# A change to a kernel

A Trainium2 kernel in Tile for eight cores. Each change is traced through the code before it is run; then its result is given, and at the end why.

## The inputs

From the reference program:

~~~python
kernel_name = 'mk_recurrent_d1_jaxref_r8_65c235'
~~~

The reference program's inputs, by name, type and shape, before any split over the cores:

~~~text
L0_attn_X: bfloat16 [8, 256, 256]
L0_attn_ln_w: bfloat16 [256]
L0_attn_ln_b: bfloat16 [256]
L0_attn_W_in: bfloat16 [256, 768]
L0_attn_b_in: bfloat16 [768]
L0_attn_W_out: bfloat16 [256, 256]
L0_attn_b_out: bfloat16 [256]
L0_ffn_gate_weight: bfloat16 [8, 256]
L0_ffn_gate_up_proj: bfloat16 [8, 1024, 256]
L0_ffn_down_proj: bfloat16 [8, 256, 512]
~~~

## The kernel

This version passes the check below.

~~~python
import numpy as np
import ml_dtypes
import concourse.bass as bass
from concourse import mybir
BF = mybir.dt.bfloat16
F32 = mybir.dt.float32
ALU = mybir.AluOpType
ACTF = mybir.ActivationFunctionType
AX = ("core_a", "core_b", "hbm")
S = 256
D = 256
I = 512
E = 8
CB = 16
N0, N1 = 32, 64
NSLOT = N0 + N1
PIECES = (32, 32, 16, 16)
QUARTER = 64
EARLY = 32
LN_EPS = 1e-5
def input_shard_spec():
    return {"L0_attn_X": (AX, None, None)}
def _tables():
    bf = ml_dtypes.bfloat16
    rot = D // 2
    inv = 1.0 / 10000.0 ** (np.arange(0, rot, 2, dtype=np.float32) / rot)
    fr = np.repeat(np.arange(S, dtype=np.float32)[:, None] * inv[None, :], 2, axis=-1)
    cos, sin = np.cos(fr), np.sin(fr)
    sgn = np.tile(np.array([-1.0, 1.0], np.float32), rot // 2)
    sins = sin * sgn[None, :]
    c2 = np.concatenate([cos[:128], cos[128:], sins[:128], sins[128:], cos.T, sins.T], axis=1).astype(bf)
    return c2
def kernel(tc, ins, outs):
    nc = tc.nc
    out = outs[0]
    X = ins["L0_attn_X"]
    c2d = nc.inline_tensor(_tables(), name="c2tab")
    with (
        tc.sbuf_pool(name="sb", bufs=1) as sb,
        tc.sbuf_pool(name="wk", bufs=3) as wk,
        tc.psum_pool(name="psg", bufs=4) as psg,
        tc.psum_pool(name="psd", bufs=2) as psd,
        tc.psum_pool(name="psf", bufs=2) as psf,
        tc.manual_schedule(),
    ):
        def T(shape, dt, name):
            return sb.tile(shape, dt, name=name)
        def G(name):
            return psg.tile([128, 512], F32, tag="g", name=name)
        def Dn(name):
            return psd.tile([128, 512], F32, tag="d", name=name)
        def F(name):
            return psf.tile([128, 512], F32, tag="f", name=name)
        mm = nc.tensor.matmul
        V, Sc, Po = nc.vector, nc.scalar, nc.gpsimd
        x = T([128, 2, D], BF, "x")
        c2 = T([128, 1024], BF, "c2")
        gwr = T([E, D], BF, "gwr")
        gu = T([128, 8, D], BF, "gu")
        dp = T([128, 2, I], BF, "dp")
        win = T([128, 2, 3 * D], BF, "win")
        wout = T([128, 2, D], BF, "wout")
        row = T([1, 5 * D], BF, "row")
        bkb = T([128, D], BF, "bkb")
        bob = T([128, D], BF, "bob")
        xr = [T([128, E, 2, n], BF, f"xr{i}") for i, n in enumerate((N0, N1))]
        yr = [T([128, n // CB, D], BF, f"yr{i}") for i, n in enumerate(PIECES)]
        every = T([16, 8, 1], F32, "every")
        og = [T([128, 8, D], BF, f"og{h}") for h in range(2)]
        b_in = ins["L0_attn_b_in"]
        gu_in, dp_in = ins["L0_ffn_gate_up_proj"], ins["L0_ffn_down_proj"]
        nc.sync.dma_start(out=x[:], in_=X[0].rearrange("(t p) d -> p t d", p=128))
        pida = nc.scalar.partition_id()
        nc.scalar.dma_start(out=gu[:], in_=gu_in[bass.ds(pida, 1)].rearrange("o (k p) h -> p (o k) h", p=128))
        nc.sync.dma_start(out=gwr[:], in_=ins["L0_ffn_gate_weight"][:, :])
        nc.sync.dma_start(out=row[:, 0:768], in_=b_in[None, :])
        nc.sync.dma_start(out=win[:], in_=ins["L0_attn_W_in"].rearrange("(k p) o -> p k o", p=128))
        pid = nc.sync.partition_id()
        nc.sync.dma_start(out=dp[:], in_=dp_in[bass.ds(pid, 1)].rearrange("o (k p) i -> p (o k) i", p=128))
        nc.sync.dma_start(out=bkb[:], in_=b_in[None, 256:512].broadcast_to([128, D]))
        nc.sync.dma_start(out=c2[:], in_=c2d[:])
        idx = T([128, 128], BF, "idx")
        ident_ = T([128, 128], BF, "ident")
        stri_ = T([128, 128], BF, "stri")
        stlo = T([128, 128], BF, "stlo")
        iota = T([128, NSLOT, E], BF, "iota")
        ones = T([128, 128], BF, "ones")
        nones = T([128, 128], BF, "nones")
        mhalf = T([128, 4], F32, "mhalf")
        warm = T([128, 512], BF, "warm")
        dum = T([128, 1], F32, "dum")
        V.memset(warm[:], 0.0)
        V.memset(dum[:], 0.0)
        Po.iota(idx[:], [[1, 128]], base=0, channel_multiplier=-1, allow_small_or_imprecise_dtypes=True)
        nc.gpsimd.dma_start(out=row[:, 768:1024], in_=ins["L0_attn_ln_w"][None, :])
        nc.gpsimd.dma_start(out=row[:, 1024:1280], in_=ins["L0_attn_ln_b"][None, :])
        Po.iota(iota[:], [[1, NSLOT], [0, E]], base=-256, channel_multiplier=0, allow_small_or_imprecise_dtypes=True)
        V.memset(nones[:], -1.0)
        V.memset(ones[:], 1.0)
        V.memset(mhalf[:], -0.5)
        lim = T([128, 2], BF, "lim")
        V.memset(lim[:], float(NSLOT - 256))
        for n in range(2):
            V.memset(lim[128 - (n + 1) * EARLY:128 - n * EARLY, 1:2], float(sum(PIECES[0:n + 2]) - 256))
        for n in range(2):
            V.memset(lim[n * QUARTER:(n + 1) * QUARTER, 0:1], float(sum(PIECES[0:n + 1]) - 256))
        Sc.activation(dum[:], dum[:], ACTF.Silu)
        pwarm = F("pwarm")
        def fill(n, w=512):
            for _ in range(n):
                mm(pwarm[:, 0:w], warm[:, 0:128], warm[:, 0:w], start=True, stop=True)
        fill(4)
        fill(1, 192)
        ident, stri = ident_[:], stri_[:]
        V.tensor_scalar(ident, idx[:], 0.0, None, ALU.is_equal)
        V.tensor_scalar(stri, idx[:], 0.0, None, ALU.is_gt)
        V.tensor_scalar(stlo[:], idx[:], 0.0, None, ALU.is_lt)
        V.scalar_tensor_tensor(stri, ident, -256.0, stri, ALU.mult, ALU.add)
        V.scalar_tensor_tensor(stlo[:], ident, -256.0, stlo[:], ALU.mult, ALU.add)
        cosN = lambda t: c2[:, t * 128:(t + 1) * 128]
        sinN = lambda t: c2[:, 256 + t * 128:256 + (t + 1) * 128]
        cosT, sinT = c2[:, 512:768], c2[:, 768:1024]
        with tc.collective(
            replica_groups=[list(range(8))],
            shared_outs=[t[:] for t in (*xr, *yr, *og, every)],
            sems=13,
        ) as cc:
            def a2a(k, dst, src, acq, kind="rearrange", pat="R p S c -> S p R c"):
                inc = cc.remote_dma_broadcast_einops(dst, src, remote_sem=cc.sems[k], **{kind: pat})
                return lambda n=1: cc.wait_inc(cc.sems[k], inc * n, acquire=[acq])
            st = T([128, 2, 6], F32, "st")
            mv = T([128, 2, 2], F32, "mv")
            ve = T([128, 4], F32, "ve")
            rs_ = T([128, 2], F32, "rs")
            rs = rs_[:]
            r2 = T([128, 2], F32, "r2")
            half = T([128, 2], F32, "half")
            V.memset(half[:], 0.5)
            nmr = T([128, 2], F32, "nmr")
            gT = T([128, 2, E], BF, "gT")
            gc = T([128, 2, 2, E], BF, "gc")
            xT = T([128, 2, 2, 128], BF, "xT")
            m8 = T([128, 2, 8], F32, "m8")
            lg = T([128, 2, E], F32, "lg")
            mask = T([128, 2, E], BF, "mask")
            xn = T([128, 2, D], BF, "xn")
            dg = T([128, 2, 128], BF, "dg")
            hT = T([128, 2, S], BF, "hT")
            guT = T([128, 2, 8, 128], BF, "guT")
            dpT = T([128, 4, D], BF, "dpT")
            col = T([128, 9], F32, "col")
            tp = nc.tensor.transpose
            def B(pool, name):
                return pool.tile([128, 1024], BF, tag={psg: "g", psd: "d", psf: "f"}[pool], name=name)
            def tgu(q, pool):
                pt = B(pool, f"ptg{q}")
                for k in range(2):
                    for j in range(2):
                        tp(pt[:, (k * 2 + j) * 128:(k * 2 + j + 1) * 128], gu[:, q + 4 * j, k * 128:(k + 1) * 128], ident)
                return lambda eng: eng(guT[:].rearrange("p k (j q) i -> p q k j i", q=4)[:, q], pt[:, 0:512].rearrange("p (k j i) -> p k j i", k=2, j=2))
            def tdp(q, pool):
                pt = B(pool, f"ptd{q}")
                for j in range(2):
                    for k in range(2):
                        tp(pt[:, (j * 2 + k) * 128:(j * 2 + k + 1) * 128], dp[:, k, (q * 2 + j) * 128:(q * 2 + j + 1) * 128], ident)
                return lambda eng: eng(dpT[:, q * 2:q * 2 + 2, :], pt[:, 0:512].rearrange("p (j d) -> p j d", j=2))
            px = [B(psd, "px0"), B(psd, "px1")]
            pg = B(psg, "pg")
            for k in range(2):
                tp(pg[:, k * E:(k + 1) * E], gwr[:, k * 128:(k + 1) * 128], ident[0:E, 0:E])
            for h in range(2):
                for k in range(2):
                    tp(px[h][:, k * 128:(k + 1) * 128], x[:, h, k * 128:(k + 1) * 128], ident)
            V.bn_stats(st[:, 0, :], x[:, 0, :])
            V.tensor_copy(gT[:], pg[:, 0:2 * E].rearrange("p (k e) -> p k e", k=2))
            V.bn_stats(st[:, 1, :], x[:, 1, :])
            for h in range(2):
                Sc.copy(xT[:, h], px[h][:, 0:256].rearrange("p (k t) -> p k t", k=2))
            for h in range(2):
                V.bn_aggr(mv[:, h, :], st[:, h, :])
            V.tensor_scalar(ve[:, 0:2], mv[:, :, 1], LN_EPS, None, ALU.add)
            V.tensor_scalar(ve[:, 2:4], mv[:, :, 1], 1.0 + LN_EPS, LN_EPS * LN_EPS, ALU.mult, ALU.add)
            swap = lambda a: a.rearrange("p (i two) -> p i two", two=2)[:, :, ::-1]
            brot = T([1, 128], BF, "brot")
            Po.tensor_copy(brot[:].rearrange("p (i two) -> p i two", two=2), swap(row[:, 0:128]))
            Po.tensor_tensor(rs, ve[:, 0:2], mhalf[:, 0:2], ALU.pow)
            wrot = T([128, 2, 128], BF, "wrot")
            vr = T([128, 2], F32, "vr")
            pgs = G("pgs")
            for k in range(2):
                mm(pgs[:, 0:E], nones[:], gT[:, k, :], start=(k == 0), stop=(k == 1))
            fill(3, 128)
            pl = F("pl")
            for h in range(2):
                for k in range(2):
                    mm(pl[:, h * E:(h + 1) * E], xT[:, h, k, :], gT[:, k, :], start=(k == 0), stop=(k == 1))
                if h == 0:
                    fill(2, 128)
            gs = T([128, E], F32, "gs")
            V.tensor_copy(gs[:], pgs[:, 0:E])
            V.reciprocal(vr[:], ve[:, 2:4])
            V.tensor_tensor(vr[:], vr[:], ve[:, 0:2], ALU.mult)
            Po.tensor_tensor(r2[:], vr[:], half[:], ALU.pow)
            Po.tensor_copy(wrot[:].rearrange("p k (i two) -> p k i two", two=2), win[:, :, 0:128].rearrange("p k (i two) -> p k i two", two=2)[:, :, :, ::-1])
            srcs = [row[:, j * 128:(j + 1) * 128] for j in (6, 7, 8, 9, 0, 1, 4, 5)] + [brot[:]]
            def column(j):
                mm(pgs[:, 64 + j:65 + j], srcs[j], ones[0:1, 0:1], start=True, stop=True)
            for j in range(9):
                column(j)
            fill(6, 128)
            for h in range(2):
                V.scalar_tensor_tensor(lg[:, h, :], gs[:], mv[:, h, 0:1], pl[:, h * E:(h + 1) * E], ALU.mult, ALU.add)
            for h in range(2):
                V.max(m8[:, h, :], lg[:, h, :])
            V.tensor_tensor(mask[:], lg[:], m8[:, :, 1:2].broadcast_to([128, 2, E]), ALU.is_ge)
            V.scalar_tensor_tensor(nmr[:], mv[:, :, 0], -1.0, rs, ALU.mult, ALU.mult)
            Sc.activation(xn[:, 0], x[:, 0], ACTF.Identity, bias=nmr[:, 0:1], scale=rs[:, 0:1])
            V.tensor_scalar(xn[:, 1], x[:, 1], rs[:, 1:2], nmr[:, 1:2], ALU.mult, ALU.add)
            pos = pl[:, 2 * E:4 * E]
            for h in range(2):
                o_ = pos[:, h * E:(h + 1) * E]
                mm(o_, (stri, stlo[:])[h], mask[:, h, :], start=True, stop=(h == 0))
                if h:
                    mm(o_, ones[:], mask[:, 0, :], start=False, stop=True)
            posb = T([128, 2, E], BF, "posb")
            V.tensor_copy(posb[:], pos.rearrange("p (h e) -> p h e", h=2))
            P = {}
            def slots(h, i):
                c0, n = ((0, N0), (N0, N1 if h else N1 // 2))[i]
                P[h, i] = T([128, n, E], BF, f"P{h}{i}")
                V.tensor_tensor(P[h, i][:], posb[:, h].unsqueeze(1).broadcast_to([128, n, E]), iota[:, c0:c0 + n, :], ALU.is_equal)
            fl = lambda t: t[:].rearrange("p c e -> p e c")
            fk = lambda t: t[:].rearrange("p e k c -> p e (k c)")
            xg = [T([128, E, 2, n], BF, f"xg{i}") for i, n in enumerate((N0, N1))]
            V.tensor_copy(col[:], pgs[:, 64:73])
            slots(0, 0)
            slots(1, 0)
            g0 = tgu(0, psg)
            g1 = tgu(1, psg)
            g2 = tgu(2, psg)
            pgA = [Dn("pgA0"), Dn("pgA1")]
            for h in range(2):
                for k in range(2):
                    mm(pgA[k][:, 0:E * N0], xn[:, h, k * 128:(k + 1) * 128], fl(P[h, 0]), start=(h == 0), stop=(h == 1))
            for h in range(2):
                V.tensor_scalar(dg[:, h], ident, r2[:, h:h + 1], None, ALU.mult)
            g0(Sc.copy)
            g1(Sc.copy)
            for k in range(2):
                cp = (V.tensor_copy, Sc.copy)[k](xg[0][:, :, k, :], pgA[k][:, 0:E * N0].rearrange("p (e c) -> p e c", e=E))
            wx = [a2a(0, fk(xr[0]), fk(xg[0]), xr[0][:])]
            wx[0]()
            lw = nc.sync.dma_start(out=wout[:], in_=ins["L0_attn_W_out"].rearrange("(k p) o -> p k o", p=128))
            tc.add_manual_dep(lw.ins, cp.ins.name, mybir.DependencyInfo(mybir.DependencyClass.Sync, mybir.DependencyReason.DATA), reason='after the first exchange')
            nc.sync.dma_start(out=bob[:], in_=ins["L0_attn_b_out"][None, :].broadcast_to([128, D]))
            ph = [G("ph0"), G("ph1")]
            for k in range(2):
                for h in range(2):
                    mm(ph[k][:, h * 128:(h + 1) * 128], xn[:, h, k * 128:(k + 1) * 128], dg[:, h], start=True, stop=True)
            Sc.activation(hT[:, 0, :], ph[0][:, 0:256], ACTF.Identity, bias=col[:, 2:3], scale=col[:, 0:1])
            V.tensor_scalar(hT[:, 1, :], ph[1][:, 0:256], col[:, 1:2], col[:, 3:4], ALU.mult, ALU.add)
            g3 = tgu(3, psg)
            d0 = tdp(0, psf)
            d1 = tdp(1, psf)
            g2(V.tensor_copy)
            g3(Sc.copy)
            slots(1, 1)
            slots(0, 1)
            ssq = T([128, 2], F32, "ssq")
            kr, vv, KV = [], [], []
            def kvmm(h):
                tok = slice(h * 128, (h + 1) * 128)
                pk = Dn(f"pkv{h}")
                for k in range(2):
                    mm(pk[:], hT[:, k, tok], win[:, k, 256:768], start=(k == 0), stop=(k == 1))
                krh = T([128, 256], BF, f"kr{h}")
                V.tensor_tensor(krh[:], pk[:, 0:256], bkb[:], ALU.add)
                vh = T([128, 256], BF, f"v{h}")
                Sc.copy(vh[:], pk[:, 256:512])
                kr.append(krh)
                vv.append(vh)
            def krope(h):
                krf = kr[h][:]
                krh = krf.rearrange("p (i two) -> p i two", two=2)
                ka = T([128, 128], BF, f"ka{h}")
                kb = T([128, 64, 2], BF, f"kb{h}")
                sv = sinN(h).rearrange("p (i two) -> p i two", two=2)
                Po.tensor_tensor(ka[:], krf[:, 0:128], cosN(h), ALU.mult)
                Po.tensor_tensor(kb[:, :, 0], krh[:, 0:64, 1], sv[:, :, 0], ALU.mult)
                Po.tensor_tensor(kb[:, :, 1], krh[:, 0:64, 0], sv[:, :, 1], ALU.mult)
                return lambda: Po.tensor_tensor(krf[:, 0:128], ka[:], kb[:].rearrange("p i two -> p (i two)"), ALU.add)
            def kv(h):
                kvh = T([128, 256], BF, f"KV{h}")
                V.tensor_tensor(kvh[:], vv[h][:], kr[h][:], ALU.mult)
                KV.append(kvh)
            def sq(h):
                s_ = wk.tile([128, 256], BF, tag="sq", name=f"sq{h}")
                Sc.activation(s_[:], kr[h][:], ACTF.Square, accum_out=ssq[:, h:h + 1])
            nblk = [n // CB for n in PIECES]
            hid = [T([128, 4, n, E, CB], BF, f"hid{i}") for i, n in enumerate(nblk)]
            y = [T([128, n, D], BF, f"y{i}") for i, n in enumerate(nblk)]
            off = [0, 0, 32, 48]
            def gate(i, c):
                n = PIECES[i] * E
                pgt = G(f"g{i}{c}")
                go, uo = pgt[:, 0:n], pgt[:, n:2 * n]
                for o_, j in ((go, 0), (uo, 4)):
                    for k in range(2):
                        mm(o_, guT[:, k, j + c, :], xr[min(i, 1)][:, :, k, off[i]:off[i] + PIECES[i]], start=(k == 0), stop=(k == 1))
                sl = wk.tile([128, 256], BF, tag="sl", name=f"sl{i}{c}")
                Sc.activation(sl[:, 0:n], go, ACTF.Silu)
                v = lambda t: t.rearrange("p (s b a) -> p s b a", s=E, a=CB)
                return V.tensor_tensor(hid[i][:, c].rearrange("p b s a -> p s b a"), v(sl[:, 0:n]), v(uo), ALU.mult)
            def block(i, b, c, dst, f=slice(0, D)):
                mm(dst, hid[i][:, c, b].rearrange("p s a -> p (s a)"), dpT[:, c, f], start=(c == 0), stop=(c == 3))
            def sendy(i):
                return a2a(2 + i, yr[i][:].rearrange("p b d -> p (b d)"), y[i][:].rearrange("p b d -> p (b d)"), yr[i][:], pat="R (S a) f -> S (a R) f")
            PT = [T([128, 4, 128], BF, "PT0"), T([128, 6, 128], BF, "PT1")]
            Pw = {}
            def pwt(h, i):
                n = P[h, i].shape[1]
                Pw[h, i] = T([128, n, E], BF, f"Pw{h}{i}")
                Po.tensor_tensor(Pw[h, i][:], P[h, i][:], W[:, h].unsqueeze(1).broadcast_to([128, n, E]), ALU.mult)
            def pts(h, pool, eng):
                n = (4 + 2 * h) // len(eng)
                for p, e in enumerate(eng):
                    pp = B(pool, f"pp{h}{p}")
                    for k in range(n):
                        blk = p * n + k
                        i, b = divmod(blk, N0 // CB) if blk < N0 // CB else (1, blk - N0 // CB)
                        tp(pp[:, k * 128:(k + 1) * 128], Pw[h, i][:, b * CB:(b + 1) * CB].rearrange("p a e -> p (a e)"), ident)
                    e(PT[h][:, p * n:(p + 1) * n], pp[:, 0:n * 128].rearrange("p (c t) -> p c t", c=n))
            d0(Sc.copy)
            c_ = T([128, 2], F32, "c_")
            dl = T([128, 2, E], F32, "dl")
            th = T([128, 2, E], F32, "th")
            W = T([128, 2, E], BF, "W")
            kvmm(0)
            V.tensor_scalar(c_[:], m8[:, :, 0], 0.5, None, ALU.mult)
            kvmm(1)
            V.scalar_tensor_tensor(c_[:], m8[:, :, 1], 0.5, c_[:], ALU.mult, ALU.add)
            V.tensor_tensor(dl[:], lg[:], c_[:].unsqueeze(2).broadcast_to([128, 2, E]), ALU.subtract)
            inn = T([128, 2, E], BF, "inn")
            cnt = T([128, 2, E], BF, "cnt")
            fs = T([16, 1], F32, "fs")
            V.tensor_tensor(inn[:], posb[:], lim[:].unsqueeze(2).broadcast_to([128, 2, E]), ALU.is_lt)
            V.tensor_tensor(dl[:], dl[:], rs.unsqueeze(2).broadcast_to([128, 2, E]), ALU.mult)
            krope(0)()
            kadd = krope(1)
            gate(0, 0)
            Sc.activation(th[:], dl[:], ACTF.Tanh)
            pgB = [G("pgB0"), G("pgB1")]
            gate(0, 1)
            for k in range(2):
                mm(pgB[k][:], xn[:, 1, k * 128:(k + 1) * 128], fl(P[1, 1]), start=True, stop=False)
                mm(pgB[k][:].rearrange("p (e c) -> p e c", e=E)[:, :, 0:N1 // 2], xn[:, 0, k * 128:(k + 1) * 128], fl(P[0, 1]), start=False, stop=True)
            for k in range(2):
                (V.tensor_copy, Sc.copy)[k](xg[1][:, :, k, :], pgB[k][:].rearrange("p (e c) -> p e c", e=E))
            wx.append(a2a(1, fk(xr[1]), fk(xg[1]), xr[1][:]))
            kadd()
            V.scalar_tensor_tensor(W[:], th[:], 1.0, mask[:], ALU.add, ALU.mult)
            gate(0, 2)
            d1(Sc.copy)
            pq, pq2 = F("pq"), F("pq2")
            for k in range(2):
                mm(pq[:, 0:256], win[:, k, 0:128], hT[:, k, :], start=(k == 0), stop=(k == 1))
            gate(0, 3)
            for k in range(2):
                mm(pq[:, 256:512], wrot[:, k], hT[:, k, :], start=(k == 0), stop=(k == 1))
            for k in range(2):
                mm(pq2[:, 0:256], win[:, k, 128:256], hT[:, k, :], start=(k == 0), stop=(k == 1))
            sq(0)
            sq(1)
            wx[1]()
            Po.tensor_tensor(cnt[:], mask[:], inn[:], ALU.subtract)
            Po.tensor_tensor(cnt[:], cnt[:], mask[:], ALU.add)
            pwt(0, 0)
            rn = T([128, 2], BF, "rn")
            Po.tensor_tensor(rn[:], ssq[:], mhalf[:, 0:2], ALU.pow)
            kv(0)
            kv(1)
            qa = T([128, 256], BF, "qa")
            qb = T([128, 256], BF, "qb")
            qT = T([128, 2, S], BF, "qT")
            V.scalar_tensor_tensor(qa[:], pq[:, 0:256], col[:, 4:5], cosT, ALU.add, ALU.mult)
            Sc.activation(qT[:, 1, :], pq2[:, 0:256], ACTF.Identity, bias=col[:, 5:6])
            pd = {}
            def down(i, cs):
                if i not in pd:
                    pd[i] = [Dn(f"pd{i}{b}") for b in range(nblk[i])]
                for c in cs:
                    for b in range(nblk[i]):
                        block(i, b, c, pd[i][b][:, 0:256])
            def outy(i):
                for b in range(nblk[i]):
                    (Sc.copy, V.tensor_copy)[b](y[i][:, b, :], pd[i][b][:, 0:256])
                return sendy(i)
            down(0, range(4))
            pwt(0, 1)
            pwt(1, 0)
            wy0 = outy(0)
            V.scalar_tensor_tensor(qb[:], pq[:, 256:512], col[:, 8:9], sinT, ALU.add, ALU.mult)
            gate(1, 0)
            V.tensor_tensor(qT[:, 0, :], qa[:], qb[:], ALU.add)
            gate(1, 1)
            pA = F("pA")
            for j, u in enumerate((KV, kr)):
                for k in range(2):
                    for h in range(2):
                        mm(pA[:, 2 * j + k:2 * j + k + 1], u[h][:, k * 128:(k + 1) * 128], rn[:, h:h + 1], start=(h == 0), stop=(h == 1))
            mm(pA[:, 16:32], ones[:], cnt[:].rearrange("p h e -> p (h e)"), start=True, stop=True)
            fj = T([16, 16], BF, "fj")
            A = T([128, 2], F32, "A")
            A2 = T([128, 2], F32, "A2")
            woA = T([128, 2, D], BF, "woA")
            Sc.activation(fj[:], pA[0:16, 16:32], ACTF.Copy, accum_out=fs[:])
            V.tensor_tensor(A2[:], pA[:, 2:4], col[:, 6:8], ALU.mult)
            V.tensor_tensor(A[:], pA[:, 0:2], A2[:], ALU.add)
            xnb = T([128, 2, D], BF, "xnb")
            wy0()
            pwt(1, 1)
            Po.tensor_tensor(xnb[:, 0], xn[:, 0], bob[:], ALU.add)
            Po.tensor_tensor(xnb[:, 1], xn[:, 1], bob[:], ALU.add)
            gate(1, 2)
            pts(0, psg, (Sc.copy,))
            for k in range(2):
                V.tensor_scalar(woA[:, k, :], wout[:, k, :], A[:, k:k + 1], None, ALU.mult)
            gate(1, 3)
            wf = a2a(12, every[:], fs[:], every[:], kind="repeat", pat="R p c -> S p R c")
            wf()
            fm = T([1, 1], F32, "fm")
            flag = T([1, 1], mybir.dt.int32, "flag")
            V.tensor_reduce(fm[:], every[0:1].rearrange("p r c -> p (r c)"), mybir.AxisListType.X, ALU.max)
            V.tensor_scalar(flag[:], fm[:], float(2 * S), None, ALU.is_gt)
            ss = T([128, 2, D], BF, "ss")
            def att(h):
                tok = slice(h * 128, (h + 1) * 128)
                py = G(f"py{h}")
                for k in range(2):
                    mm(py[:, 0:256], qT[:, k, tok], woA[:, k, :], start=(k == 0), stop=(k == 1))
                return lambda: V.tensor_tensor(ss[:, h], py[:, 0:256], xnb[:, h], ALU.add)
            g = T([128, 2, D], BF, "g")
            o = T([128, 2, D], BF, "o")
            pf = {}
            def comb(h, blk, start=False, stop=False, more=False, n=128):
                i, b = ((0, 0), (0, 1), (1, 0), (1, 1), (2, 0), (3, 0))[blk]
                mm(pf[h][0:n, 0:256], PT[h][:, blk, 0:n], yr[i][:, b, :], start=start, stop=stop, skip_group_check=more)
            full = (slice(0, D),)
            halves = (slice(0, 128), slice(128, 256))
            ROWS = ((0, slice(0, QUARTER)), (0, slice(QUARTER, 2 * QUARTER)), (1, slice(128 - EARLY, 128)),
                    (1, slice(128 - 2 * EARLY, 128 - EARLY)), (1, slice(0, 128 - 2 * EARLY)))
            def fin(n, cols=full, steps="sma", eng=V):
                h, r = ROWS[n]
                for step in steps:
                    for f in cols:
                        if step == "s":
                            Sc.activation(g[r, h, f], pf[h][r, f], ACTF.Silu, scale=0.5)
                        elif step == "m":
                            eng.tensor_tensor(g[r, h, f], g[r, h, f], ss[r, h, f], ALU.mult)
                        else:
                            eng.tensor_tensor(o[r, h, f], g[r, h, f], x[r, h, f], ALU.add)
            def sendo(k, h, r):
                return a2a(6 + k, og[h][r], o[r, h], og[h][r], kind="repeat", pat="R p c -> S p R c")
            def store(h, r, eng=nc.sync):
                return eng.dma_start(out=out.rearrange("r (t p) f -> p t r f", p=128)[r, h], in_=og[h][r])
            down(1, range(3))
            pts(1, psg, (Sc.copy, V.tensor_copy))
            down(1, (3,))
            ss0 = att(0)
            pf[0] = F("pf0")
            comb(0, 0, start=True)
            comb(0, 1, stop=True)
            wy1 = outy(1)
            ss0()
            fin(0, eng=Po)
            gate(2, 0)
            w0 = sendo(0, *ROWS[0])
            for c in range(1, 4):
                gate(2, c)
            wy1()
            gate(3, 0)
            comb(0, 2, more=True)
            comb(0, 3, stop=True, more=True)
            fin(1, steps="sm")
            gate(3, 1)
            fin(1, steps="a")
            w1 = sendo(1, *ROWS[1])
            gate(3, 2)
            last = gate(3, 3)
            down(2, range(4))
            wy2 = outy(2)
            wy2()
            pdC = [Dn("pdC0"), G("pdC1")]
            for c in range(4):
                for j in range(2):
                    block(3, 0, c, pdC[j][:, 0:128], halves[j])
            for j in range(2):
                (Sc.copy, V.tensor_copy)[j](y[3][:, 0, halves[j]], pdC[j][:, 0:128])
            pf[1] = F("pf1")
            for blk in range(4):
                comb(1, blk, start=(blk == 0), stop=(blk == 3))
            att(1)()
            w0()
            st0 = store(*ROWS[0])
            tc.add_manual_dep(st0.ins, last.ins.name, mybir.DependencyInfo(mybir.DependencyClass.Sync, mybir.DependencyReason.DATA), reason="after the last exchange of y")
            w1()
            store(*ROWS[1])
            wy3 = sendy(3)
            parts = [(1, slice(k * 32, k * 32 + 32)) for k in (3, 2, 0, 1)]
            fin(2, steps="s")
            comb(1, 4, more=True, n=128 - EARLY)
            fin(2, steps="m")
            fin(3, steps="s")
            fin(2, steps="a")
            w3 = [sendo(2, *parts[0])]
            fin(3, steps="ma")
            w3.append(sendo(3, *parts[1]))
            wy3()
            comb(1, 5, stop=True, more=True, n=128 - 2 * EARLY)
            fin(4, halves)
            w3 += [sendo(2 + k, *parts[k]) for k in range(2, 4)]
            for k in range(4):
                w3[k]()
                store(*parts[k], (nc.sync, nc.scalar)[k % 2])
        over = nc.values_load(flag[:], skip_runtime_bounds_check_because="0 or 1")
        with tc.If(over > 0):
            pref = T([128, E], F32, "pref")
            for e in range(E):
                V.memset(pref[:, e:e + 1], float(E - e))
            one = [T([128, E], F32, f"one{j}") for j in range(2)]
            eq = T([128, E], F32, "eq")
            km = T([128, 1], F32, "km")
            Wx = T([128, 2, E], F32, "Wx")
            for h in range(2):
                for j in range(2):
                    V.tensor_tensor(eq[:], lg[:, h], m8[:, h, j:j + 1].broadcast_to([128, E]), ALU.is_equal)
                    V.tensor_tensor(eq[:], eq[:], pref[:], ALU.mult)
                    if j:
                        V.tensor_tensor(one[1][:], one[0][:], eq[:], ALU.mult)
                        V.tensor_tensor(eq[:], eq[:], one[1][:], ALU.subtract)
                    V.tensor_reduce(km[:], eq[:], mybir.AxisListType.X, ALU.max)
                    V.tensor_tensor(one[j][:], eq[:], km[:].broadcast_to([128, E]), ALU.is_equal)
                V.tensor_tensor(one[0][:], one[0][:], one[1][:], ALU.add)
                V.scalar_tensor_tensor(Wx[:, h], th[:, h], 1.0, one[0][:], ALU.add, ALU.mult)
            xnT = T([128, 2, S], BF, "xnT")
            for h in range(2):
                for k in range(2):
                    pt = B(psg, f"pn{h}{k}")
                    tp(pt[:, 0:128], xn[:, h, k * 128:(k + 1) * 128], ident)
                    V.tensor_copy(xnT[:, k, h * 128:(h + 1) * 128], pt[:, 0:128])
            acc = T([128, 2, D], F32, "acc")
            V.memset(acc[:], 0.0)
            hx = T([128, 4, S], BF, "hx")
            for e in range(E):
                Po.dma_start(out=gu[:], in_=gu_in[e].rearrange("(k p) h -> p k h", p=128))
                Po.dma_start(out=dp[:], in_=dp_in[e].rearrange("(k p) i -> p k i", p=128))
                for q in range(4):
                    tgu(q, psg)(V.tensor_copy)
                for q in range(2):
                    tdp(q, psg)(Sc.copy)
                for c in range(4):
                    px_ = G(f"gx{e}{c}")
                    for n, j in enumerate((0, 4)):
                        for k in range(2):
                            mm(px_[:, n * 256:(n + 1) * 256], guT[:, k, j + c, :], xnT[:, k, :], start=(k == 0), stop=(k == 1))
                    sl = wk.tile([128, 256], BF, tag="sl", name=f"sx{e}{c}")
                    Sc.activation(sl[:], px_[:, 0:256], ACTF.Silu)
                    V.tensor_tensor(hx[:, c, :], sl[:], px_[:, 256:512], ALU.mult)
                for h in range(2):
                    py = Dn(f"dx{e}{h}")
                    for c in range(4):
                        mm(py[:, 0:256], hx[:, c, h * 128:(h + 1) * 128], dpT[:, c, :], start=(c == 0), stop=(c == 3))
                    V.scalar_tensor_tensor(acc[:, h], py[:, 0:256], Wx[:, h, e:e + 1], acc[:, h], ALU.mult, ALU.add)
            Sc.activation(g[:], acc[:], ACTF.Silu, scale=0.5)
            V.tensor_tensor(g[:], g[:], ss[:], ALU.mult)
            V.tensor_tensor(o[:], g[:], x[:], ALU.add)
            with tc.collective(replica_groups=[list(range(8))], shared_outs=[t[:] for t in og], sems=1) as cc:
                for h in range(2):
                    inc = cc.remote_dma_broadcast_einops(og[h][:], o[:, h], remote_sem=cc.sems[0], repeat="R p c -> S p R c")
                cc.wait_inc(cc.sems[0], 2 * inc, acquire=[t[:] for t in og])
                for h in range(2):
                    Po.dma_start(out=out.rearrange("r (t p) f -> p t r f", p=128)[:, h], in_=og[h][:])
~~~

## The check

Each version is built for the chip and then run in the instruction-level simulator with its race detector on. The run must end, and the outputs must be finite and agree with the reference within bounds. A version can fail by a data race, a semaphore race, a deadlock, NaN or inf, wrong values, a read of memory that it has not written, or a refusal by the build. The simulator fills memory that was never written with NaN and refuses most reads of bytes that still belong to an earlier tile. Tile gives a tile its slot at its first write; tiles of one tag take their slots in the order in which the code first writes them, while other ready work may be reordered; a deadlock over slots is found when the kernel is built.

## Change 1, to the kernel above

~~~diff
--- before.py
+++ after.py
@@ -548,6 +548,7 @@
                     pt = B(psg, f"pn{h}{k}")
                     tp(pt[:, 0:128], xn[:, h, k * 128:(k + 1) * 128], ident)
                     V.tensor_copy(xnT[:, k, h * 128:(h + 1) * 128], pt[:, 0:128])
+            fill(12, 128)
             acc = T([128, 2, D], F32, "acc")
             V.memset(acc[:], 0.0)
             hx = T([128, 4, S], BF, "hx")
~~~

### Trace

1. The diff has one hunk. Inside `with tc.If(over > 0):`, after the loop that builds `xnT` and before `acc`, it adds `fill(12, 128)`. `fill` issues twelve times `mm(pwarm[:, 0:w], warm[:, 0:128], warm[:, 0:w], start=True, stop=True)` with w = 128. It touches `warm` (SBUF, read) and `pwarm` (PSUM, pool `psf`, tag "f", `bufs=2`, one bank per tile). No semaphore, shape or index elsewhere changes.

2. Operand legality. `warm` is a [128, 512] bf16 tile in the pool `sb`, written by `V.memset(warm[:], 0.0)` before the first fill, and nothing overwrites it. The output is 128 fp32 columns, a quarter of a bank. The shapes match those of the earlier fills, so the instruction itself is legal and reads written bytes.

3. Does the result matter? No line reads `pwarm`, and every fill has `start=True`. The data cannot reach an output through `pwarm` itself. What is left is who owns the bank.

4. Lifetime of `pwarm` before the change. Its first write is `fill(4)`, followed by `fill(1, 192)`, `fill(3, 128)`, `fill(2, 128)` and `fill(6, 128)`. The last one stands just after the `column(j)` loop. After that its slot could go back to tag "f".

5. Tiles of tag "f" in the order of first writes: `pwarm`, `pl`, `ptd0`, `ptd1` (from `tdp(0, psf)` and `tdp(1, psf)`), `pq`, `pq2`, `pA`, `pf0`, `pf1`. That is nine tiles over two slots. `pwarm` and `pl` take both slots, and in the passing code `ptd0` and `ptd1` take over the two released ones.

6. Lifetime after the change. A tile is released after all its accessors, writes included, and the last accessor of `pwarm` is now in the `If`. The `If` stands after the whole first collective, and its contents are scheduled as one unit. So `pwarm` holds one of the two slots throughout the main body, and `ptd0` to `pf1` have one slot at most.

7. Can the chain run on one slot? `pl` is last read by `V.tensor_copy(posb[:], ...)`, issued before `tdp(0, psf)`, so `ptd0` can take that slot. `ptd1` then needs `d0(Sc.copy)`. On the Scalar queue that copy comes after `g3(Sc.copy)`, whose transposes precede both `tdp` calls, so it can run. `pq` needs `d1(Sc.copy)`, written just before it. These trips close.

8. The next trip is `pq, pq2 = F("pq"), F("pq2")`. `pq2` is first written by `mm(pq2[:, 0:256], win[:, k, 128:256], ...)`. It needs `pq` to be released. The readers of `pq` are the line for `qa` and the line for `qb`, which reads `pq[:, 256:512]`.

9. Can `qb` run first? On the Vector queue `qb` is written after `wy0 = outy(0)`, whose second copy, `V.tensor_copy` for b = 1, reads `pd[0][1]`. `down(0, range(4))` writes that on the tensor queue after the `pq2` matmuls. With the written order kept, as `tc.manual_schedule()` suggests, the cycle is: the `pq2` matmul waits for `qb`, `qb` is behind the copy of `pd[0][1]`, the copy waits for `down(0)`, and `down(0)` is behind the `pq2` matmul.

10. Would a different slot rule avoid this? If slots rotate strictly, `ptd0` needs the slot of `pwarm` itself. It then waits for matmuls in the `If`. The `If` is opened on `flag`, computed from `every`, which waits on the exchange of `fs`, taken from `pA`, a later tile of the same tag. That is a cycle too. Only a free choice of slot together with a reordering, such as hoisting `qb` ahead of `outy(0)`, would escape, and the exact reordering left by `tc.manual_schedule()` is not printed.

11. Remaining place: could the late fill instead overwrite the bank under `pf1`? That would need the slot to be given away while an accessor of `pwarm` is still pending, which the release rule in step 6 excludes. The other tags, "g" and "d", gain no tile, and no SBUF is added.

12. Weighing: no wrong data arises, because nothing reads `pwarm`, and operands are legal. The fault met first is the slot held from the start of the kernel to the conditional block, with eight other tiles of the tag wanting two slots and `pq`, `pq2` live together. The forecast is a deadlock over slots of tag "f", found when the kernel is built. A refusal of a late use of `pwarm` by some builder check is the less likely alternative.

Verdict before the run: it deadlocks (chance of passing: 4 in 100).

### Result

The version deadlocked.

~~~text
concourse.bass_interp.DeadlockException: Deadlock detected!
Tile pq2_426 (needed by I-439, InstMatmult from kernel.py::371) is waiting for a slot of tag 'f' of pool 'psf' (bufs=2); all of that tag's slots are held by pq_425, pwarm_168.
If the tiles on a line above must be live at the same time, raise bufs= for their tag or give some of them another tag.
Core 0, ins I-440, InstMatmult from kernel.py::371 deadlocked waiting for instruction I-439, InstMatmult from kernel.py::371 to start in instruction I-440
Core 0, ins I-460, InstActivation from kernel.py::386 deadlocked waiting for instruction I-440, InstMatmult from kernel.py::371 to complete in instruction I-460
Core 0, ins I-463, InstMatmult from kernel.py::315 deadlocked waiting for instruction I-440, InstMatmult from kernel.py::371 to start in instruction I-463
Core 0, ins I-464, InstMatmult from kernel.py::315 deadlocked waiting for instruction I-463, InstMatmult from kernel.py::315 to start in instruction I-464
Core 0, ins I-465, InstMatmult from kernel.py::315 deadlocked waiting for instruction I-464, InstMatmult from kernel.py::315 to start in instruction I-465
Core 0, ins I-467, InstMatmult from kernel.py::315 deadlocked waiting for instruction I-465, InstMatmult from kernels/tile
~~~

## Trying a fix

Steps 6, 8 and 9 found this fault: `pwarm_168` and `pq_425` hold both slots of tag 'f' (bufs=2), and `pq2_426`, needed by I-439, waits. The added `fill(12, 128)` must write a tile first written inside the `If`, so that `pwarm_168` is released early again.

~~~diff
--- before.py
+++ after.py
@@ -549,4 +549,5 @@
                     tp(pt[:, 0:128], xn[:, h, k * 128:(k + 1) * 128], ident)
                     V.tensor_copy(xnT[:, k, h * 128:(h + 1) * 128], pt[:, 0:128])
+            pwarm = F("pwarmx")
             fill(12, 128)
             acc = T([128, 2, D], F32, "acc")
~~~

`fill` looks up `pwarm` when called, so the twelve matmuls write `pwarmx`, while the earlier fills keep the first tile, released after `fill(6, 128)`. Tag "f" then has its old order of tiles plus one at the end. `pwarmx` needs a slot of `pf0` or `pf1`, whose readers all stand before the `If`. The new risk is a tile of this pool first written inside the arm, but tags "g" and "d" already do that there. Chance of passing: 94 in 100.

The patched version passed the check.

The run confirms that the deadlock is gone once the late matmuls write `pwarmx`; the patched version was not run on a chip. The patch cures the fault for the check. It gives up no part of the change: all twelve matmuls stay in the `If` with the same operands and width. They need a slot of tag "f" that the tiles of the main body have released. A tile from `Dn` in the arm would likely do as well.

## Why change 1 failed

The deciding rule is Tile's own: a slot is released only after all accessors of its tile, writes included, whether or not anything reads the result. `start=True` on each fill discards old data but does not end the tile's hold on its slot. Before the change `fill(6, 128)` was the last access to `pwarm`, so the later tiles of tag "f" had both slots to share, enough for `pq` and `pq2` together.

On a chip. The build stops while the instructions are being ordered, so no program exists and nothing reaches a chip.

The trace in hindsight. Steps 6, 8 and 9 decided it and hold: `pwarm` kept alive into the `If`, then `pq2` needing a slot before `pq` is read to the end. The recount agrees: nine tiles of tag "f", two slots, two blocks in `pd[0]` because `PIECES[0]` is 32 and `CB` is 16.

Step 10 was left open between strict rotation and a free choice of slot. The message settles it for the free choice, since `pwarm` and `pq` are the holders and both `ptd` tiles had got through. It also shows that no reordering of `qb` escaped. Step 9 rested on a guess about what `tc.manual_schedule()` keeps in order; the Vector leg is not in the printed part of the message.

The patched version passed with the twelve matmuls still in the conditional block, so the late access to the old tile was the fault, and the late matmuls themselves were not.

To carry over. When a change adds an access to an old pooled tile far later in the kernel, find the tile's previous last access and replay the later tiles of its tag with one slot fewer, looking for a point where more of them must be live together than the slots that remain.
